# A change to a kernel

A Trainium2 kernel in raw Bass. Each change is traced through the code before it is run; then its result is given, and at the end why.

## The inputs

The reference program's inputs, by name, type and shape:

~~~text
x: float32 [64, 64, 1024]
cond_512: float32 [64, 128]
L0_cond_weights: float32 [4, 64, 64, 3]
L0_cond_biases: float32 [4, 64]
L0_cond_mod_w: float32 [4, 64, 128]
L0_cond_mod_b: float32 [4, 64]
L0_attn_Lambda_ri: float32 [64, 2]
L0_attn_p_ri: float32 [64, 2]
L0_attn_q_ri: float32 [64, 2]
L0_attn_Vc_ri: float32 [64, 64, 2]
L0_attn_Ct_ri: float32 [1, 64, 2]
L0_attn_Bp: float32 [64, 1]
L0_attn_D: float32 [1]
L0_attn_log_step: float32 [1]
L0_cond2_weights: float32 [4, 64, 64, 3]
L0_cond2_biases: float32 [4, 64]
L0_cond2_mod_w: float32 [4, 64, 128]
L0_cond2_mod_b: float32 [4, 64]
L0_ffn_W_base: float32 [1024, 1024]
L0_ffn_b_base: float32 [1024]
L0_ffn_W_router: float32 [8, 1024]
L0_ffn_A: float32 [8, 16, 1024]
L0_ffn_B: float32 [8, 1024, 16]
~~~

## The kernel

This version passes the check below. Parts that the changes do not touch are left out, as marked.

~~~python
import itertools
from contextlib import ExitStack
import numpy as np
import concourse.bass as bass
from concourse import mybir
F32 = mybir.dt.float32
FR = mybir.dt.float32r
I32 = mybir.dt.int32
U32 = mybir.dt.uint32
ALU = mybir.AluOpType
ACT = mybir.ActivationFunctionType
AX = mybir.AxisListType
B, C, L = 64, 64, 1024
P = 128
SD = 128
NL, KW = 4, 3
TILES = B // 2
# ... lines 18 to 22 left out
H = L // 2
# ... lines 24 to 43 left out
SPUN = 3
# ... lines 45 to 126 left out
def build(nc, d, out):
    with ExitStack() as ctx:
        def sb(name, shape, dt=F32, c=ctx):
            return c.enter_context(nc.sbuf_tensor(name, shape, dt))
        def sem(name):
            return ctx.enter_context(nc.semaphore(name))
        sh = Shared()
        sh.psum = [ctx.enter_context(nc.psum_tensor(f"psum{i}", [P, 2, 512], F32)) for i in range(4)]
# ... lines 135 to 205 left out
    for n, (to, s, k, frm, i) in enumerate(edge_pairs()[4 * half:4 * half + 4]):
        ins = nc.gpsimd.tensor_copy(sh.xe[to, :, s, k], xg[frm, :, s, i])
# ... lines 208 to 216 left out
    for to, s, k, frm, i in edge_pairs():
        ins = nc.scalar.activation(sh.xe[to, :, s, k], xg[frm, :, s, i], ACT.Copy)
# ... lines 219 to 222 left out
        ins = nc.tensor.matmul(bank[:, 0:EB * 10], sh.m0f[:, e // 2, q, :], sh.xe[:, :, :, 2 * q:2 * q + 5],
                               start=q == 0, stop=q == 1)
# ... lines 225 to 228 left out
        ins = nc.tensor.matmul(bank[:, 0:EB * 8], sh.em1[:, e // 2, q, :], sh.ae[:, :, :, q:q + 4], start=q == 0, stop=q == 1)
# ... lines 230 to 233 left out
        ins = nc.tensor.matmul(bank[LOW, 0:EB * 12], sh.em2[:, e // 2, q, :],
                               view(flat4(sh.de), q, (18, EB), (11, 2), (1, 6)), start=q == 0, stop=q == 1)
# ... lines 236 to 239 left out
        ins = nc.tensor.matmul(bank[LOW, 0:EB * 4], sh.em3[:, e // 2, q, :], sh.ee[:, :, :, q:q + 2], start=q == 0, stop=q == 2)
# ... lines 241 to 248 left out
def edge_scale(nc, ve, sh, e, src):
# ... lines 250 to 253 left out
    nc.vector.tensor_tensor(sh.xg[:, :, :], src, sh.tabs[:, e // 2, T_IN, g:g + EB].unsqueeze(2).to_broadcast([P, EB, 8]),
                            ALU.mult).then_inc(sh.edge_scaled, 1)
    nc.vector.tensor_scalar(sh.apadf[:, :, :], sh.tabs[:, e // 2, T_B1, g:g + EB].unsqueeze(2).to_broadcast([P, EB, 4]),
                            -1.0, None, ALU.mult)
def edge_ve0(nc, ve, sh, e, bank):
    V, c, g = nc.vector, e // 2, EB * (e % 2)
# ... lines 260 to 269 left out
def edge_pads(nc, eng, sh, e):
# ... lines 271 to 275 left out
    pool.tensor_tensor(sh.apad_l[:, c, g:g + EB, :], sh.apadf[:, :, :], sh.apad_h[:, c, g:g + EB, :].bitcast(F32),
                       ALU.subtract).then_inc(sh.apad_ready, 1)
def edge_pads_first(nc, ve, sh):
    V = nc.vector
# ... lines 280 to 282 left out
    V.tensor_tensor(sh.apad_l[:, 0, 0:EB, :], sh.apadf[:, :, :], sh.apad_h[:, 0, 0:EB, :].bitcast(F32),
                    ALU.subtract).then_inc(sh.apad_ready, 1)
# ... lines 285 to 293 left out
    V, g = nc.vector, EB * (e % 2)
# ... lines 295 to 299 left out
    ins = V.tensor_tensor(corner, corner, sh.tabs[:, e // 2, T_C0:T_C0 + 2, g:g + EB].rearrange("p s b -> p b s"), ALU.add)
# ... lines 301 to 310 left out
    V = nc.vector
# ... lines 312 to 315 left out
        ins = V.tensor_tensor(view(flat4(sh.ee), 1, (8, EB), (3, 2), (1, 3), rows=half), prod[:, :, :, odd:6:2],
                              edge_tab(sh, e, T_B3, 3, LOW), ALU.add)
    ins.then_inc(sh.edge_mid, 1)
def edge_ve3(nc, ve, sh, e, bank):
    V, c, g = nc.vector, e // 2, EB * (e % 2)
# ... lines 321 to 324 left out
        ins = V.tensor_scalar(sh.vfix[half, c, g:g + EB, :], prod[:, :, :, odd], sh.vec[LOW, 1, c, 3:4], None, ALU.add)
    ins.then_inc(sh.vfix_ready, 1)
def program(nc, d, out, sb, sem, sh):
# ... lines 328 to 336 left out
    xs_h = sb("xs_h", [P, 2, H + 2], FR)
    xs_l = sb("xs_l", [P, 2, H + 2], FR)
# ... lines 339 to 343 left out
    vbuf = sb("vbuf", [P, 2 * H + 2 * Q])
    v3 = vbuf[:, 0:2 * H].rearrange("p (b n) -> p b n", b=2)
    by_odd = vbuf[:, 2 * H:].rearrange("p (m b) -> p b m", b=2)
    u_h = sb("u_h", [P, KT, 2, C], FR)
    u_l = sb("u_l", [P, KT, 2, C], FR)
    u_spun = [view(t, 0, (512, 2), (32, 2), (64, 8), (1, 32)) for t in (u_h, u_l)]
# ... lines 350 to 364 left out
    xr = sb("xr", [P, 2, H])
# ... lines 366 to 369 left out
    xo = sb("xo", [P, L])
    s_odd = xo[:, 0:3 * P].rearrange("p (j b c) -> p j b c", j=3, b=2)
    s_sum = xo[:, H:H + 3 * P].rearrange("p (j b c) -> p j b c", j=3, b=2)
# ... lines 373 to 379 left out
    s_spun = [view(t, 0, (32, 2), (64, 6), (1, 32)) for t in (s_h, s_l)]
    s_runs = view(s_in, 0, (32, 2), (64, 6), (1, 32))
    u_runs = view(xo, 0, (512, 2), (256, 2), (32, 8), (1, 32))
    hwT_h, hwT_l = s_h[:, 0, :], s_h[:, 1, :]
    with ExitStack() as early:
        def tb(name, shape, dt=F32):
# ... lines 386 to 470 left out
    x1w_in = sem("x1w_in")
    y1_hi, y1_lo, step1_done, c1_hi, c1_lo = sem("y1_hi"), sem("y1_lo"), sem("step1_done"), sem("c1_hi"), sem("c1_lo")
    step2_done, blur = sem("step2_done"), sem("blur")
# ... lines 474 to 480 stand in the diff
    u_hi, u_lo = sem("u_hi"), sem("u_lo")
    odd_out, sum_ready, s_hi, s_lo = sem("odd_out"), sem("sum_ready"), sem("s_hi"), sem("s_lo")
    s4_both, s4_done, x1_both, x1_ready = sem("s4_both"), sem("s4_done"), sem("x1_both"), sem("x1_ready")
# ... lines 484 to 487 left out
    bt_in, bt_hi, bt_lo, bbase_in = sem("bt_in"), sem("bt_hi"), sem("bt_lo"), sem("bbase_in")
    ps_step, ps_p = psum[0][:, 0, :], psum[0][:, 1, :]
    ps_q = psum[1]
# ... lines 491 to 496 left out
    thirds = [(ps_p[:, 0:W3RD], 0, W3RD), (ps_q[:, 0, 0:W3RD + 2], W3RD, W3RD + 2),
              (ps_q[:, 1, 0:W3RD], 2 * W3RD + 2, W3RD)]
    sums = [(ps_p[:, ER + E:W3RD], 0, W3RD - ER - E)] + [(ps, o - ER - E, n) for ps, o, n in thirds[1:]]
    def at(g, n=1, i=0):
        return n * g + i + 1
    def here(*tiles_):
        return all(0 <= g <= LAST for g in tiles_)
    def place(g):
        return g // TILES, g % TILES
# ... lines 506 to 518 left out
    def by_thirds(k):
        return k >= TILES - 2
    def parts(k, m):
        return TILES - 2 + 3 * (k - TILES + 2) + m + 1
    def style(i, stage):
        return i == STYLE_TURN + stage
    def group(g):
        return g // (TILES // 2) if g % (TILES // 2) == 0 else None
    ps_late = ps_q[:, 1, :]
    ps_style, ps_demod = (ps_step, ps_late), (ps_p, ps_late)
    ps_beta = (ps_q[:, 0, :], ps_late)
    ps_ssm, ps_toep = ps_q[:, 1, :], ps_q[:, :, :]
    def tail(r):
        return bass.AP(tensor=kcol.tensor, offset=kcol.offset + 1 - r, ap=[list(kcol.ap[0]), [1, 2], [2, P]])
    def fold(buf, sums):
        slots, tasks = iter(range(8)), []
        for to, half, terms in sums:
            spare = [buf[half, P * n:P * n + P].rearrange("p (c o) -> p c o", c=2) for n in itertools.islice(slots, len(terms) - 1)]
            tasks.append((to, [(w, f, at_) for (w, f), at_ in zip(terms, [to] + spare)]))
        return tasks
    def fold1():
        return fold(xr[:, :, :].rearrange("p q n -> p (q n)"),
# ... lines 541 to 549 left out
    def by_blocks(g):
        return here(g) and TILES < g < LAST
# ... lines 552 to 555 left out
    def spun(g):
        return here(g) and SPUN <= g < TILES
    def turned_f(g):
        return u_f if by_blocks(g) else ps_x
    def first(g):
        return here(g) and place(g)[0] == 0
# ... lines 562 to 565 left out
    def blurred(engine, queue, c):
        queue.wait_ge(w3_in, 32)
        for k, to in enumerate((r_f[:, c, :, :], r_t[:, 0, :, :], r_t[:, 1, :, :])):
            engine.tensor_tensor(to, w3T[:, c, k, :].unsqueeze(1).to_broadcast([P, TAPS, C]),
                                 blurc[:, k, :].unsqueeze(2).to_broadcast([P, TAPS, C]), ALU.mult).then_inc(r_terms, 1)
# ... lines 571 to 575 left out
    with nc.Block() as block:
        @block.sync
        def _(sp):
# ... lines 579 to 603 left out
            def spin(g):
                sp.wait_ge(tr_done, at(g))
                sp.dma_start(sh.spin, xo[:, :]).then_inc(spin_out, 16)
                sp.wait_ge(spin_out, 16 * (g - SPUN + 1))
                sp.wait_ge(s4_done, at(g - 1))
                for t in range(4):
                    src = bass.AP(tensor=sh.spin.tensor, offset=sh.spin.offset + 2 * P * t, ap=[[L, 32], [32 * L, 4], [1, 2 * P]])
                    sp.dma_start(xo[32 * t:32 * t + 32, :].rearrange("p (f n) -> p f n", f=4), src).then_inc(u_land, 16)
            def body(i):
                if spun(i - 1):
                    spin(i - 1)
                if first(i - 2):
                    _, t = place(i - 2)
                    sp.wait_ge(x1_ready, t + 1)
                    for b in range(2):
                        sp.dma_start(x1d[one(t), :, b, :].rearrange("t (q c) n -> (t c) q n", q=2), xr[C * b:C * b + C, :, :])\
# ... lines 620 to 638 left out
                if second(i - 1):
                    _, t = place(i - 1)
                    if t == 0:
                        sp.wait_ge(x1_out, 32 * TILES)
                    else:
                        sp.wait_ge(xo_ready, t)
                    for b in range(2):
                        sp.dma_start(xr[C * b:C * b + C, :, :], x1d[one(t), :, b, :].rearrange("t (q c) n -> (t c) q n", q=2))\
# ... lines 647 to 659 left out
                if first(i - 1):
# ... lines 661 to 663 left out
                    sp.dma_start(xr[:, :, :], d["x_row"][one(t), :, :, :].rearrange("t p q n -> (t p) q n")).then_inc(xr_in, 16)
# ... lines 665 to 667 left out
                    from_dram()
                if chunk(i):
                    n = i - CHUNK_TURN
                    if n:
                        sp.wait_ge(w_lo, n)
                    sp.dma_start(wst[:, :], d["ffn"][:, n * CHUNK:(n + 1) * CHUNK]).then_inc(wst_in, 16)
                if turn_is(i, TILES):
                    sp.wait_ge(s_lo, TILES)
                    sp.dma_start(xo[:, :], d["ffn_B"]).then_inc(bt_in, 16)
                if second(i - 1):
                    _, t = place(i - 1)
                    if t == 0:
                        sp.wait_ge(bt_lo, 1)
# ... lines 681 to 686 left out
            def ends(g):
                sp.wait_ge(x1_out, 32 * (TILES // 2 if g == 0 else TILES))
                sp.wait_ge(sh.edge_laid, 2 + g)
                for s in range(2):
                    for b in range(2):
                        src = x1d[16 * g:16 * g + 16, :, b, (H - 4) * s:(H - 4) * s + 4].rearrange("t p n -> p t n")
                        sp.dma_start(sh.xg[:, b:EB:2, 4 * s:4 * s + 4], src).then_inc(sh.edge_in, 16)
            iterations(sp, body)
            sp.wait_ge(out_done, 16 * (TILES - 1) + 16 * len(sums))
        @block.gpsimd
        def _(pool):
            G = nc.gpsimd
            G.memset(zero[:, :], 0.0).then_inc(zero_set, 1)
            G.memset(flat4(sh.xe), 0.0)
            G.memset(flat4(sh.de), 0.0)
            G.memset(flat4(sh.ee), 0.0)
            G.memset(flat4(sh.em1), 0.0).then_inc(sh.edge_pads, 1)
            for t in (xs_h, xs_l):
                G.memset(t[:, :, 0:1].bitcast(F32), 0.0)
            for o in (0, 7 * C):
                G.memset(vm_ff[:, :, o:o + C], 0.0)
            for t in (as_h, as_l):
                ins = G.memset(t[:, :, Q:Q + 1].bitcast(F32), 0.0)
            ins.then_inc(pads_ready, 1)
            pool.wait_ge(pads_ready, 1)
            def squares(c):
                pool.wait_ge(wT1_in if c else wT_in, 16)
                w = wT[:, c, :, :, :].rearrange("p l k o -> p (l k o)")
                G.tensor_tensor(wsq[:, c, :, :, :].rearrange("p l k o -> p (l k o)"), w, w, ALU.mult).then_inc(wsq_step, 1)
            def square_sums(c):
                pool.wait_ge(wsq_step, 2 * c + 1)
                G.tensor_tensor(wsq[:, c, :, 0, :], wsq[:, c, :, 0, :], wsq[:, c, :, 1, :], ALU.add).then_inc(wsq_step, 1)
            def square_sums_end(c):
                pool.wait_ge(wsq_step, 2 * c + 2)
                for h in range(2):
                    ins = G.tensor_tensor(wsqT[:, c, :, h, :], wsq[:, c, :, 0, :], wsq[:, c, :, 2, :], ALU.add)
# ... lines 723 to 725 left out
            def tap_sums(c):
                pool.wait_ge(fold_in, 32)
                for l, s in enumerate(summed(c)):
                    for h in range(2):
                        ins = G.tensor_tensor(wsum[:, l, c, h, :], s[:, 0, :], s[:, 1, :], ALU.add)
                ins.then_inc(wsum_step, 1)
            def tap_sums_end(c):
                pool.wait_ge(wsum_step, 2 * c + 1)
                for l, s in enumerate(summed(c)):
                    for h in range(2):
                        ins = G.tensor_tensor(wsum[:, l, c, h, :], wsum[:, l, c, h, :], s[:, 2, :], ALU.add)
                ins.then_inc(wsum_step, 1)
            def mats_low(c):
                pool.wait_ge(mats_hi, 2 * c + 1)
                G.tensor_tensor(cm_l[c][:, :, :], cmf[:, c, :, :], cm_h[c][:, :, :].bitcast(F32), ALU.subtract)\
                    .then_inc(mats_lo, 1)
            def pairs_low(c):
                pool.wait_ge(mats_hi, 2 * c + 2)
                G.tensor_tensor(m0_l[c][:, :, :], m0f[:, c, :, :], m0_h[c][:, :, :].bitcast(F32), ALU.subtract).then_inc(mats_lo, 1)
            def r_low(c):
                pool.wait_ge(r_hi, c + 1)
                G.tensor_tensor(r_l[:, c, :, :], r_f[:, c, :, :], r_h[:, c, :, :].bitcast(F32), ALU.subtract).then_inc(r_lo, 1)
# ... lines 748 to 750 left out
            blurred(G, pool, 0)
# ... lines 752 to 756 left out
            def folded(n, tasks):
                pool.wait_ge(em_first, n)
                pool.wait_ge(in_lo, 1)
                for r in range(1, KW):
                    for to, terms in tasks:
                        if r < len(terms):
                            ins = G.tensor_tensor(to, to, terms[r][2], ALU.add)
# ... lines 764 to 767 left out
            def combined(g):
                pool.wait_ge(pair_out, at(g, 2, 1))
                pool.wait_ge(third_out, at(g, 2, 1))
                G.tensor_tensor(v3[:, :, 1:H:2], v3[:, :, 1:H:2], by_odd, ALU.subtract).then_inc(v3_odd, 1)
                pool.wait_ge(v3_odd, at(g, 2, 0))
                G.tensor_tensor(v3[:, :, 1:H - 1:2], v3[:, :, 1:H - 1:2], v3[:, :, 2:H:2], ALU.subtract).then_inc(v3_odd, 1)
                pool.wait_ge(v3_odd, at(g, 2, 1))
                G.tensor_tensor(v3[:, :, 0:H:2], v3[:, :, 0:H:2], by_odd, ALU.add).then_inc(v3_val, 1)
            def sum_low(g):
# ... lines 777 to 782 stand in the diff
            def pair_sums_low(g):
                pool.wait_ge(vs_hi, at(g))
                if g:
                    pool.wait_ge(third_done, at(g - 1, 2, 1))
                G.tensor_tensor(vs_l[:, :, :, :], vs_f, vs_h[:, :, :, :].bitcast(F32), ALU.subtract)\
                    .then_inc(vs_lo, 1)
            def inputs(g):
                pool.wait_ge(in_hi, at(g))
                G.tensor_tensor(xs_l[:, :, 1:H + 1], xin[:, :, :], xs_h[:, :, 1:H + 1].bitcast(F32), ALU.subtract).then_inc(in_lo, 1)
            def matrices_summed():
                G.tensor_tensor(ms_f[:, :], m0f[:, 1, 0, :], m0f[:, 1, 1, :], ALU.add).then_inc(ms_sum, 1)
            def matrices_low():
                pool.wait_ge(ms_hi, 1)
                G.tensor_tensor(ms_l[:, :], ms_f[:, :], ms_h[:, :].bitcast(F32), ALU.subtract).then_inc(ms_lo, 1)
            def input_differences(g):
                odd, even = xin[:, :, 1:H:2], xin[:, :, 0:H:2]
                pool.wait_ge(in_scaled, at(g))
                G.tensor_tensor(dif[:, :, 1:Q], xin[:, :, 1:H - 1:2], xin[:, :, 2:H:2], ALU.subtract).then_inc(dif_set, 1)
                pool.wait_ge(dif_set, nth(g, 2, 0))
                G.tensor_tensor(odd, odd, even, ALU.subtract).then_inc(dif_set, 1)
            def even_inputs_low(g):
                pool.wait_ge(z_hi, nth(g))
                G.tensor_tensor(z_l[:, :, :], xin[:, :, 0:H:2], z_h[:, :, :].bitcast(F32), ALU.subtract).then_inc(z_lo, 1)
            def differences_low(g):
                pool.wait_ge(in_hi, at(g))
                G.tensor_tensor(d_l[:, :, 0, :], dif[:, :, :], d_h[:, :, 0, :].bitcast(F32), ALU.subtract)
                G.tensor_tensor(d_l[:, :, 1, :], xin[:, :, 1:H:2], d_h[:, :, 1, :].bitcast(F32), ALU.subtract).then_inc(in_lo, 1)
            def column_sums_low(g):
                pool.wait_ge(as_hi, at(g))
                G.tensor_tensor(as_l[:, :, 0:Q], a_f[:, :, :], as_h[:, :, 0:Q].bitcast(F32), ALU.subtract)\
                    .then_inc(as_lo, 1)
            def body(i):
                if here(i) and not halved(i + 1):
                    pair_sums_low(i)
                if first(i - 1) and not spun(i - 1):
# ... lines 818 to 823 stand in the diff
                    _, t = place(i - 1)
                    pool.wait_ge(bbase_in, 16 * (t + 1))
                    pool.wait_ge(x1r_in, 32 * (t + 1))
                    G.tensor_tensor(xo[:, :].rearrange("p (n q) -> p n q", q=2), xr[:, :, :].rearrange("p q n -> p n q"),
                                    xo[:, :].rearrange("p (n q) -> p n q", q=2), ALU.add).then_inc(xo_ready, 1)
                if halved(i + 2):
# ... lines 830 to 835 stand in the diff
                        pool.wait_ge(xo_ready, place(i - 1)[1] + 1)
                for half in range(2):
                    for e in edges(i, 2 + half):
                        edge_lay(nc, pool, sh, e, half)
# ... lines 840 to 876 left out
        def _(act):
# ... lines 878 to 895 left out
            def terms_of(tasks):
                for to, terms in tasks:
# ... lines 898 to 934 left out
            def scaled1(g):
                c, t = place(g)
                if t == 0:
                    act.wait_ge(mid_ready, c + 1)
                    act.wait_ge(x1w_in, 16)
                for b in range(2):
                    ins = A(y1_h[:, :, b, :], x1w[:, c, :, :], ACT.Copy, scale=tab(c, t, b, T_S2))
                ins.then_inc(y1_hi, 1)
# ... lines 943 to 966 left out
            def inputs_high(g):
                act.wait_ge(in_scaled, at(g))
                A(xs_h[:, :, 1:H + 1], xin[:, :, :], ACT.Copy).then_inc(in_hi, 1)
            def even_inputs(g):
                act.wait_ge(in_scaled, at(g))
                A(z_h[:, :, :], xin[:, :, 0:H:2], ACT.Copy).then_inc(z_hi, 1)
                A(dif[:, :, 0:1], xin[:, :, 0:1], ACT.Copy, scale=-1.0).then_inc(dif_begin, 1)
            def differences_high(g):
# ... lines 975 to 977 left out
                A(d_h[:, :, 1, :], xin[:, :, 1:H:2], ACT.Copy).then_inc(in_hi, 1)
            def layer0_halved(g):
# ... lines 980 to 982 left out
                for b in range(2):
# ... lines 984 to 986 left out
                    if b == 0 and group(g) is not None:
# ... lines 988 to 998 left out
            def layer0(g):
# ... lines 1000 to 1003 left out
                for b in range(2):
# ... lines 1005 to 1007 left out
                    if b == 0 and group(g) is not None:
# ... lines 1009 to 1011 left out
                    A(a_f[:, b, 1:Q], ps_x[:, b, 2:H:2], ACT.Copy, scale=tab(c, t, b, T_S1)).then_inc(a_odd, 1)
                    A(by_parity(a_h, b), ps_x[:, b, :].rearrange("p (m r) -> p r m", r=2), ACT.Copy, scale=tab(c, t, b, T_S1))\
                        .then_inc(a_hi, 1)
            def pads(g):
# ... lines 1016 to 1018 left out
                for to, pad in ((a_h, sh.apad_h), (a_l, sh.apad_l)):
                    whole = to[:, :, :].rearrange("p b n -> p (b n)")
# ... lines 1021 to 1023 left out
            def row_ends(g):
                c, t = place(g)
                act.wait_ge(v3_val, at(g))
                if group(g) is not None:
                    act.wait_ge(sh.vfix_ready, group(g) + 1)
                A(v3[:, :, 0:H:H - 1], sh.vfix[:, c, batches(t), :], ACT.Copy).then_inc(v3_fix, 1)
            def pair_evacuated(g, b):
# ... lines 1031 to 1034 left out
                A(view(vbuf, H * b, (2 * H + b - H * b, 2), (2, Q)), ps_pair.rearrange("p (r m) -> p r m", r=2), ACT.Identity,
                  scale=tab(c, t, b, T_S4), bias=tab(c, t, b, T_BETA)).then_inc(pair_out, 1)
            def third_evacuated(g):
                c, t = place(g)
                act.wait_ge(third_done, at(g, 2, 1))
                for b in range(2):
                    A(v3[:, b, 1:H:2], ps_third[:, Q * b:Q * b + Q], ACT.Identity, scale=tab(c, t, b, T_S4),
                      bias=tab(c, t, b, T_BETA4)).then_inc(third_out, 1)
            def turned(g):
# ... lines 1044 to 1046 left out
                A(u_h[:, :, :, :].rearrange("m k b c -> m b k c"), turned_f(g)[:, :, :].rearrange("m b (k c) -> m b k c", c=C),
                  ACT.Copy).then_inc(u_hi, 1)
            def landed(g):
                act.wait_ge(u_land, 64 * (g - SPUN + 1))
                for q in range(2):
                    ins = A(u_spun[0][:, q], u_runs[:, q], ACT.Copy)
                ins.then_inc(u_hi, 1)
            def first_turns():
                scaled1(0)
# ... lines 1056 to 1062 left out
                scaled1(1)
# ... lines 1064 to 1073 left out
                scaled1(2)
                edge_double_first(nc, act, sh, ps_p)
# ... lines 1076 to 1085 left out
            def body(i):
# ... lines 1087 to 1090 left out
                    if here(i):
                        pair_evacuated(i, 0)
                    turned(i - 1)
                elif spun(i - 1):
# ... lines 1095 to 1100 stand in the diff
                    if turn_is(i, 1):
                        toeplitz()
                    if here(i):
                        pair_evacuated(i, 0)
# ... lines 1105 to 1109 left out
                if first(i - 1) and not spun(i - 1):
                    act.wait_ge(sum_ready, at(i - 1))
                    A(s_h[:, :, :].rearrange("m j (b c) -> m j b c", b=2), s_sum, ACT.Copy).then_inc(s_hi, 1)
                if turn_is(i, 1):
                    toeplitz_differences()
                if halved(i + 1):
                    composed_out(i + 1)
# ... lines 1117 to 1122 stand in the diff
                    A(bt_h, xo[:, :], ACT.Copy, scale=LORA).then_inc(bt_hi, 1)
# ... lines 1124 to 1130 stand in the diff
                    inputs(i + 2)
                if by_blocks(i):
                    row_ends(i)
# ... lines 1134 to 1139 left out
                if here(i) and not by_blocks(i) and not spun(i):
# ... lines 1141 to 1166 left out
        def _(ve):
# ... lines 1168 to 1173 left out
            def per_channel(i, c):
                return vec[:, i, c, :].unsqueeze(2).to_broadcast([P, NL, B])
# ... lines 1176 to 1193 left out
            def scales(c):
# ... lines 1195 to 1200 left out
                V.tensor_tensor(T[T_B1], D[1], vec[:, 1, c, 0:1].to_broadcast([P, B]), ALU.mult).then_inc(beta_ready, 1)
                V.tensor_tensor(T[T_S1], D[0], D[1], ALU.mult)
                link(V.tensor_copy(T[T_S4], D[3]))
            def shifts(c):
                T = [tabs[:, c, i, :] for i in range(NTAB)]
                V.tensor_tensor(T[T_B2], sty[:, c, 2, :], vec[:, 1, c, 1:2].to_broadcast([P, B]), ALU.mult)
                V.memset(tabs[:, c, T_C0:T_C0 + 2, :], 0.0)
                link(V.tensor_tensor(T[T_B3], sty[:, c, 3, :], vec[:, 1, c, 2:3].to_broadcast([P, B]), ALU.mult))
# ... lines 1209 to 1211 left out
            def through(c, l):
# ... lines 1213 to 1219 left out
                else:
                    link(V.tensor_tensor(x_, x_, vec[:, 1, c, 3:4].to_broadcast([P, B]), ALU.add))
# ... lines 1222 to 1229 left out
            def state_vectors():
# ... lines 1231 to 1237 left out
                for xr_, xim, re, im, nim in XS:
                    V.scalar_tensor_tensor(out=re, in0=yv[:, :, 1], scalar=xim, in1=re, op0=ALU.mult, op1=ALU.add)
                    last = V.scalar_tensor_tensor(out=nim, in0=yv[:, :, 0], scalar=xim, in1=im, op0=ALU.mult,
                                                  op1=ALU.subtract)
# ... lines 1242 to 1244 left out
            def state_halves():
                ve.wait_ge(roles_in, 32)
                for k, v in enumerate((va, vb)):
                    V.tensor_tensor(vbd[:, k, :, :], v[:, :, :].rearrange("p a b -> p (a b)").unsqueeze(1).to_broadcast([P, 2, 8]),
                                    mask.unsqueeze(2).to_broadcast([P, 2, 8]), ALU.mult)
# ... lines 1250 to 1290 left out
            def times(re, im, ar, ai, br, bi):
# ... lines 1292 to 1295 left out
                V.tensor_tensor(re, cx[:, 12, :], cx[:, 13, :], ALU.subtract)
                link(V.tensor_tensor(im, cx[:, 14, :], cx[:, 15, :], ALU.add))
            def transfer():
# ... lines 1299 to 1315 left out
                for c in range(2):
                    last = V.tensor_tensor(Y[10 + c], F[0][c], Y[8 + c], ALU.subtract)
# ... lines 1318 to 1335 left out
            def toeplitz():
                ve.wait_ge(kcol_ready, 1)
                V.tensor_tensor(tdif[:, 0, :], kcol[:, 0:L:2], kcol[:, 1:L + 1:2], ALU.subtract)
                V.tensor_tensor(tdif[:, 1, :], kcol[:, 2:L + 2:2], kcol[:, 1:L + 1:2], ALU.subtract).then_inc(tdif_ready, 1)
                ve.wait_ge(tail_hi, 1)
                for r in range(2):
                    ins = V.tensor_tensor(sh.tail_l[:, r, :, :], tail(r), sh.tail_h[:, r, :, :].bitcast(F32), ALU.subtract)
                ins.then_inc(toep_lo, 1)
                ve.wait_ge(toep_hi, 1)
                V.tensor_tensor(toep_l[:, 0, :], kcol[:, 1:L + 1:2], toep_h[:, 0, :].bitcast(F32), ALU.subtract).then_inc(toep_lo, 1)
            def toeplitz_differences():
                ve.wait_ge(tdif_ready, 1)
                ve.wait_ge(toep_hi, 2)
# ... lines 1349 to 1355 stand in the diff
                        ins = V.tensor_scalar(y1_h[:, :, b, :], x1w[:, c, :, :], tabs[:, c, T_S2, batch(t, b)], None, ALU.mult)
                    ins.then_inc(y1_hi, 1)
                ve.wait_ge(y1_hi, at(g))
                for b in range(2):
                    ins = V.scalar_tensor_tensor(out=y1_l[:, :, b, :], in0=x1w[:, c, :, :], scalar=tabs[:, c, T_S2, batch(t, b)],
                                                 in1=y1_h[:, :, b, :].bitcast(F32), op0=ALU.mult, op1=ALU.subtract)
                ins.then_inc(y1_lo, 1)
            def composed1(g):
                c, t = place(g)
                ve.wait_ge(c1_hi, at(g))
                for b in range(2):
                    ins = V.scalar_tensor_tensor(out=c1_l[:, :, b, :], in0=ps_taps[:, :, b, :],
                                                 scalar=tabs[:, c, T_S3, batch(t, b)], in1=c1_h[:, :, b, :].bitcast(F32),
                                                 op0=ALU.mult, op1=ALU.subtract)
# ... lines 1370 to 1376 left out
            def composed2(g):
                for b in range(2):
                    ve.wait_ge(vm_hi, at(g, 2, b))
                    V.tensor_tensor(vm_l[:, b, :], vm_ff[:, b, :], vm_h[:, b, :].bitcast(F32), ALU.subtract).then_inc(vm_lo, 1)
            def layer0_halved(g):
                c, t = place(g)
                for b in range(2):
# ... lines 1384 to 1386 left out
                    V.tensor_tensor(y, y, shared[:, b, :].unsqueeze(1).to_broadcast([P, 2, Q]), ALU.add).then_inc(y_sum, 1)
                for b in range(2):
                    ve.wait_ge(a_hi, at(g, 2, b))
                    V.scalar_tensor_tensor(out=by_parity(a_l, b), in0=ps_x[:, b, :].rearrange("p (r m) -> p r m", r=2),
                                           scalar=tabs[:, c, T_S1, batch(t, b)], in1=by_parity(a_h, b).bitcast(F32),
                                           op0=ALU.mult, op1=ALU.subtract).then_inc(a_lo, 1)
                ve.wait_ge(a_odd, at(g, 2, 1))
                for b in range(2):
                    ins = V.scalar_tensor_tensor(out=a_f[:, b, :], in0=ps_x[:, b, Q:H], scalar=tabs[:, c, T_S1, batch(t, b)],
                                                 in1=a_f[:, b, :], op0=ALU.mult, op1=ALU.add)
                ins.then_inc(as_sum, 1)
            def layer0(g):
# ... lines 1399 to 1402 left out
                for b in range(2):
                    ve.wait_ge(a_hi, at(g, 2, b))
                    V.scalar_tensor_tensor(out=by_parity(a_l, b), in0=ps_x[:, b, :].rearrange("p (m r) -> p r m", r=2),
                                           scalar=tabs[:, c, T_S1, batch(t, b)], in1=by_parity(a_h, b).bitcast(F32),
                                           op0=ALU.mult, op1=ALU.subtract).then_inc(a_lo, 1)
                ve.wait_ge(a_odd, at(g, 2, 1))
                for b in range(2):
                    ins = V.scalar_tensor_tensor(out=a_f[:, b, :], in0=ps_x[:, b, 1:H:2],
# ... lines 1411 to 1413 left out
            def turned(g):
                ve.wait_ge(u_hi, at(g))
                V.tensor_tensor(u_l[:, :, :, :].rearrange("m k b c -> m b k c"),
                                turned_f(g)[:, :, :].rearrange("m b (k c) -> m b k c", c=C),
                                u_h[:, :, :, :].rearrange("m k b c -> m b k c").bitcast(F32), ALU.subtract).then_inc(u_lo, 1)
            def turn(g, n0, n1):
                if n0 == 0:
                    ve.wait_ge(v3_fix, at(g))
                    ve.wait_ge(u_lo, at(g - 1))
                for n in range(n0, n1):
                    frm, to = slice(32 * (n % 4), 32 * (n % 4) + 32), slice(32 * (n // 4), 32 * (n // 4) + 32)
                    ins = V.transpose(u_f[to, :, :].rearrange("p b (k n) -> p b k n", n=P)[:, :, :, frm],
                                      v3[frm, :, :].rearrange("p b (k n) -> p b k n", n=P)[:, :, :, to])
                if n1 == 16:
# ... lines 1428 to 1441 stand in the diff
                if group(g) is not None:
# ... lines 1443 to 1449 stand in the diff
                ins.then_inc(tr_done, 1)
            def even_and_odd(g):
                V.tensor_copy(s_odd.rearrange("m j b c -> m b j c"),
                              ps_x[:, :, :].rearrange("m b (j q c) -> m b j q c", q=2, c=C)[:, :, 0:3, 0, :]).then_inc(odd_out, 1)
                ve.wait_ge(odd_out, at(g))
                V.tensor_tensor(s_sum.rearrange("m j b c -> m b j c"),
                                ps_x[:, :, :].rearrange("m b (j q c) -> m b j q c", q=2, c=C)[:, :, 0:3, 1, :],
                                s_odd.rearrange("m j b c -> m b j c"), ALU.add).then_inc(sum_ready, 1)
            def residual_begin(g):
                ve.wait_ge(xr_in, 16 * (g + 1))
                ve.wait_ge(s4_tail, at(g))
# ... lines 1461 to 1470 stand in the diff
            def router_begin(k):
                g = GATE * k
                ve.wait_ge(pe_gate, k + 1)
                V.tensor_copy(logit[:, :], ps_p[:, ER:ER + E])
                V.max(top[:, :], ps_p[:, ER:ER + E]).then_inc(gate_step, 1)
                ve.wait_ge(gate_step, g + 1)
                V.max_index(topi[:, :], top[:, :], logit[:, :]).then_inc(gate_step, 1)
            def router_end(k):
                g = GATE * k
                w1, e_ = ps_p[:, ER:ER + E], gate[:, 1:2]
# ... lines 1481 to 1491 left out
                V.scalar_tensor_tensor(out=hw[:, :].rearrange("p (e r) -> p e r", r=R),
                                       in0=ps_p[:, 0:ER].rearrange("p (e r) -> p e r", r=R), scalar=gate[:, 3:4],
                                       in1=wexp[:, 0, :].unsqueeze(2).to_broadcast([P, E, R]),
                                       op0=ALU.mult, op1=ALU.mult).then_inc(hw_ready, 1)
            def lora(k):
# ... lines 1497 to 1499 left out
                V.tensor_tensor(hwT_l, ps_hwT, hwT_h.bitcast(F32), ALU.subtract).then_inc(hwT_lo, 1)
# ... lines 1501 to 1511 left out
            def first_turns():
# ... lines 1513 to 1524 left out
                scaled1(0)
# ... lines 1526 to 1534 left out
                scaled1(1)
                edge_ve0(nc, ve, sh, 0, ps_p)
# ... lines 1537 to 1546 left out
                edge_ve1(nc, ve, sh, 0, ps_p)
                twiddles()
                scaled1(2)
# ... lines 1550 to 1552 left out
                edge_ve2(nc, ve, sh, 0, ps_p)
                edge_ve3(nc, ve, sh, 0, ps_p)
# ... lines 1555 to 1561 left out
            def crowded(i):
                return bool(edges(i, 1)) or turn_is(i, 5) or any(style(i, k) for k in (-3, 0, 1, 2))
# ... lines 1564 to 1584 left out
            def body(i):
                if here(i - 1) and not spun(i - 1):
                    turned(i - 1)
                if first(i - 1) and not spun(i - 1):
# ... lines 1589 to 1593 left out
                if here(i + 2):
                    scaled1(i + 2)
                if turn_is(i, 1):
                    toeplitz_differences()
                if chunk(i - 1):
# ... lines 1599 to 1601 left out
                    V.tensor_tensor(wt_l[:, o], wst[:, :], wt_h[:, o].bitcast(F32), ALU.subtract).then_inc(w_lo, 1)
                if turn_is(i, TILES + 1):
                    ve.wait_ge(bt_hi, 1)
                    V.scalar_tensor_tensor(out=bt_l, in0=xo[:, :], scalar=LORA, in1=bt_h.bitcast(F32),
                                           op0=ALU.mult, op1=ALU.subtract).then_inc(bt_lo, 1)
# ... lines 1607 to 1616 stand in the diff
                    inserted(i)
                if by_blocks(i):
                    turn(i, 0, 4)
                if second(i - 1):
                    router_begin(place(i - 1)[1])
                if by_blocks(i):
                    turn(i, 4, 10)
                if second(i - 1):
                    router_end(place(i - 1)[1])
                if here(i + 1):
# ... lines 1627 to 1638 stand in the diff
                if second(i - 1):
                    output(place(i - 1)[1])
            first_turns()
# ... lines 1642 to 1644 left out
        def _(pe):
            def product(to, parts, first_, last):
                ins = None
                for n, (stat_h, stat_l, mov_h, mov_l) in enumerate(parts):
                    end = last and n == len(parts) - 1
                    nc.tensor.matmul(to, stat_h, mov_h, start=first_ and n == 0, stop=False, skip_group_check=True)
                    nc.tensor.matmul(to, stat_h, mov_l, start=False, stop=False, skip_group_check=True)
                    ins = nc.tensor.matmul(to, stat_l, mov_h, start=False, stop=end, skip_group_check=True)
# ... lines 1653 to 1707 left out
            def layer0(g):
# ... lines 1709 to 1712 left out
                if g in (0, TILES):
                    pe.wait_ge(mats_lo, 2 * c + 2)
                pe.wait_ge(in_lo, at(g))
                for b in range(2):
                    product(ps_x[:, b, :], [(m0_h[c][:, q, :], m0_l[c][:, q, :], xs_h[:, b, q:q + H], xs_l[:, b, q:q + H])
                                            for q in range(2)], True, True).then_inc(l0_done, 1)
            def step1(g):
                c, _ = place(g)
                if g in (0, TILES):
# ... lines 1722 to 1728 left out
            def step2(g):
                c, _ = place(g)
                if g in (0, TILES):
# ... lines 1732 to 1765 left out
            def s4_rows(g, k):
                if spun(g):
                    return [view(t, 512 * (k % 2) + P * (k // 2), (1, P)) for t in (u_h, u_l)]
                return rows(k)
            def s4(g, i):
                pe.wait_ge(pair_out, at(g + 1, 2, 1))
                if g == 0:
# ... lines 1773 to 1793 stand in the diff
                                    for j in js], js[0] == 0, False)
            def ffn_by_parts(g):
                ps, o, w = thirds[0]
                pe.wait_ge(u_hi, at(g))
                for j in range(KT):
                    for wt in (wt_h, wt_l):
                        nc.tensor.matmul(ps, rows(j)[0], wt[:, WCOLS * j + o:WCOLS * j + o + w], start=j == 0 and wt is wt_h,
                                         stop=False, skip_group_check=True)
                pe.wait_ge(u_lo, at(g))
# ... lines 1803 to 1821 left out
            def first_turns():
# ... lines 1823 to 1825 left out
                edge_pe0(nc, pe, sh, 0, ps_p)
# ... lines 1827 to 1832 left out
                edge_pe1(nc, pe, sh, 0, ps_p)
# ... lines 1834 to 1842 left out
                edge_pe2(nc, pe, sh, 0, ps_p)
                layer0(1)
                pe.wait_ge(folds, 2)
                edge_pe3(nc, pe, sh, 0, ps_p)
# ... lines 1847 to 1852 left out
            def body(i):
                if here(i):
                    if first(i - 2):
# ... lines 1856 to 1863 left out
                for k, stage in enumerate((edge_pe0, edge_pe1, edge_pe2, edge_pe3)):
                    for e in edges(i, 4 + k):
                        if i - 2 < TILES:
                            pe.wait_ge(x1_ready, i - 1)
                        else:
                            pe.wait_ge(out_ready, i - 1 - TILES)
                        stage(nc, pe, sh, e, ps_late)
                if any(style(i, k) for k in (-3, -2, 3, 4, 5)):
                    pe.wait_ge(x1_ready, i - 1)
# ... lines 1873 to 1879 left out
                if here(i + 1):
                    if here(i - 1) and not by_blocks(i - 1) and not spun(i - 1):
                        pe.wait_ge(u_lo, at(i - 1))
                        if first(i - 1):
                            pe.wait_ge(sum_ready, at(i - 1))
                    layer0(i + 1)
                if spun(i - 1) and here(i + 2):
                    pe.wait_ge(blur, at(i + 1))
                    step1(i + 2)
                if first(i - 1):
                    if i > 1:
                        pe.wait_ge(x1_ready, i - 1)
# ... lines 1892 to 1894 left out
                if second(i - 1):
# ... lines 1896 to 1898 left out
                    else:
                        pe.wait_ge(u_lo, at(i - 1))
                    if t == 0:
                        pe.wait_ge(x1_ready, TILES)
# ... lines 1903 to 1909 left out
                if here(i + 2) and not spun(i - 1):
# ... lines 1911 to 1913 left out
                if second(i - 1):
# ... lines 1915 to 1937 left out
                    else:
                        ffn(2, range(KT // 2, KT))
                        pe.wait_ge(hwT_lo, t + 1)
                        if turn_is(i, TILES + 1):
# ... lines 1942 to 1945 left out
                if here(i) and not by_blocks(i) and not spun(i):
# ... lines 1947 to 1975 left out
~~~

## The check

Each version is built for the chip and then run in the instruction-level simulator with its race detector on. The run must end, and the outputs must be finite and agree with the reference within bounds. A version can fail by a data race, a semaphore race, a deadlock, NaN or inf, wrong values, a read of memory that it has not written, or a refusal by the build. The simulator fills memory that was never written with NaN and refuses most reads of bytes that still belong to an earlier tile.

## Change 1, to the kernel above

~~~diff
--- before.py
+++ after.py
@@ -474,7 +474,7 @@
     pair_done, pair_out, third_done, third_out = sem("pair_done"), sem("pair_out"), sem("third_done"), sem("third_out")
     v3_odd, v3_val, v3_fix, tr_done = sem("v3_odd"), sem("v3_val"), sem("v3_fix"), sem("tr_done")
     in_scaled = sem("in_scaled")
-    spin_out, u_land = sem("spin_out"), sem("u_land")
+    spin_out, u_land, odd_lo = sem("spin_out"), sem("u_land"), sem("odd_lo")
     ms_sum, ms_hi, ms_lo = sem("ms_sum"), sem("ms_hi"), sem("ms_lo")
     z_hi, z_lo, dif_set, dif_begin = sem("z_hi"), sem("z_lo"), sem("dif_set"), sem("dif_begin")
     y_sum, shared_done, shared_out = sem("y_sum"), sem("shared_done"), sem("shared_out")
@@ -777,6 +777,11 @@
                 pool.wait_ge(s_hi, at(g))
                 G.tensor_tensor(s_l[:, :, :].rearrange("m j (b c) -> m j b c", b=2), s_sum,
                                 s_h[:, :, :].rearrange("m j (b c) -> m j b c", b=2).bitcast(F32), ALU.subtract).then_inc(s_lo, 1)
+            def landed(g):
+                pool.wait_ge(u_hi, at(g))
+                G.tensor_tensor(u_spun[1][:, 1], u_runs[:, 1], u_spun[0][:, 1].bitcast(F32), ALU.subtract).then_inc(odd_lo, 1)
+                pool.wait_ge(s_hi, at(g))
+                G.tensor_tensor(s_spun[1], s_runs, s_spun[0].bitcast(F32), ALU.subtract).then_inc(s_lo, 1)
             def pair_sums(g):
                 pool.wait_ge(vm_lo, at(g, 2, 1))
                 G.tensor_tensor(vs_f, vm_f[:, :, :, 0, :], vm_f[:, :, :, 1, :], ALU.add).then_inc(vs_sum, 1)
@@ -818,6 +823,8 @@
                     sum_low(i - 1)
                 if here(i):
                     combined(i)
+                if spun(i - 1):
+                    landed(i - 1)
                 if halved(i + 2):
                     input_differences(i + 2)
                 if second(i - 1):
@@ -830,6 +837,8 @@
                     even_inputs_low(i + 2)
                 if any(edges(i, n) for n in (2, 3)) or 2 <= i <= 6:
                     pool.wait_ge(v3_val, at(i))
+                    if spun(i - 1):
+                        pool.wait_ge(s_lo, at(i - 1))
                     if halved(i + 2):
                         pool.wait_ge(z_lo, nth(i + 2))
                     if second(i - 1):
@@ -1095,6 +1104,8 @@
                     if here(i):
                         act.wait_ge(tr_done, at(i - 1))
                         pair_evacuated(i, 0)
+                    if here(i + 2):
+                        scaled1(i + 2)
                 else:
                     if here(i - 1):
                         turned(i - 1)
@@ -1117,6 +1128,8 @@
                 if here(i):
                     pair_evacuated(i, 1)
                     third_evacuated(i)
+                if spun(i - 1):
+                    landed(i - 1)
                 if turn_is(i, TILES + 1):
                     act.wait_ge(s4_done, TILES)
                     act.wait_ge(bt_in, 16)
@@ -1124,7 +1137,6 @@
                 if here(i + 1):
                     layer0(i + 1)
                 if spun(i - 1):
-                    landed(i - 1)
                     act.wait_ge(sum_ready, at(i - 1))
                     A(s_spun[0], s_runs, ACT.Copy).then_inc(s_hi, 1)
                 if halved(i + 2):
@@ -1349,7 +1361,7 @@
                 V.tensor_tensor(toep_l[:, 1:3, :], tdif[:, :, :], toep_h[:, 1:3, :].bitcast(F32), ALU.subtract).then_inc(toep_lo, 1)
             def scaled1(g):
                 c, t = place(g)
-                if g > 2:
+                if g > 2 and not spun(g - 3):
                     if t == 0:
                         ve.wait_ge(mid_ready, c + 1)
                     for b in range(2):
@@ -1428,14 +1440,10 @@
                     ins.then_inc(tr_done, 1)
             def landed(g):
                 ve.wait_ge(u_land, 64 * (g - SPUN + 1))
+                ve.wait_ge(s_lo, at(g - 1))
                 V.tensor_tensor(s_runs, u_runs[:, 0, :, 0:6], u_runs[:, 1, :, 0:6], ALU.add).then_inc(sum_ready, 1)
-                ve.wait_ge(sum_ready, at(g))
                 ve.wait_ge(u_hi, at(g))
-                for q in range(2):
-                    ins = V.tensor_tensor(u_spun[1][:, q], u_runs[:, q], u_spun[0][:, q].bitcast(F32), ALU.subtract)
-                ins.then_inc(u_lo, 1)
-                ve.wait_ge(s_hi, at(g))
-                V.tensor_tensor(s_spun[1], s_runs, s_spun[0].bitcast(F32), ALU.subtract).then_inc(s_lo, 1)
+                V.tensor_tensor(u_spun[1][:, 0], u_runs[:, 0], u_spun[0][:, 0].bitcast(F32), ALU.subtract).then_inc(u_lo, 1)
             def spin(g):
                 c, t = place(g)
                 ve.wait_ge(v3_val, at(g))
@@ -1443,7 +1451,10 @@
                     ve.wait_ge(sh.vfix_ready, group(g) + 1)
                 V.tensor_copy(v3[:, :, 0:H:H - 1], sh.vfix[:, c, batches(t), :]).then_inc(v3_fix, 1)
                 ve.wait_ge(v3_fix, at(g))
-                ve.wait_ge(s_lo, at(g - 1))
+                if spun(g - 1):
+                    ve.wait_ge(odd_lo, g - SPUN)
+                else:
+                    ve.wait_ge(s_lo, at(g - 1))
                 for b in range(2):
                     ins = V.transpose(view(xo, 32 * b, (256, 4), (64, 4), (1, 32)),
                                       v3[:, b, :].rearrange("p (n t x) -> p t n x", t=4, x=32))
@@ -1461,10 +1472,20 @@
                 V.tensor_tensor(xr[:, :, 3 * P:H], ps_tail.rearrange("p (q n) -> p q n", q=2), xr[:, :, 3 * P:H], ALU.add)\
                     .then_inc(x1_tail, 1)
                 ve.wait_ge(x1_tail, at(g))
+                if spun(g):
+                    return
                 ve.wait_ge(s4_both, at(g))
                 V.tensor_tensor(xr[:, :, :], ps_p.unsqueeze(1).to_broadcast([P, 2, H]), xr[:, :, :], ALU.add)\
                     .then_inc(x1_both, 1)
             def residual_end(g):
+                if spun(g):
+                    ve.wait_ge(s4_both, at(g))
+                    V.tensor_tensor(xr[:, :, :], ps_q[:, :, :], xr[:, :, :], ALU.add).then_inc(x1_both, 1)
+                    ve.wait_ge(x1_both, at(g))
+                    ve.wait_ge(s4_done, at(g))
+                    V.tensor_tensor(xr[:, :, :], ps_p.unsqueeze(1).to_broadcast([P, 2, H]), xr[:, :, :], ALU.add)\
+                        .then_inc(x1_ready, 1)
+                    return
                 ve.wait_ge(x1_both, at(g))
                 ve.wait_ge(s4_done, at(g))
                 V.tensor_tensor(xr[:, :, :], ps_q[:, :, :], xr[:, :, :], ALU.add).then_inc(x1_ready, 1)
@@ -1607,10 +1628,10 @@
                 row_ends(i)
                 if second(i - 1):
                     inserted(i)
+                if spun(i - 1):
+                    landed(i - 1)
                 if here(i + 1):
                     layer0(i + 1)
-                if spun(i - 1):
-                    landed(i - 1)
                 if spun(i):
                     spin(i)
                 if not second(i - 1):
@@ -1627,12 +1648,12 @@
                     composed2(i + 1)
                 if first(i - 1):
                     residual_begin(i - 1)
-                    if crowded(i) and here(i + 2):
+                    if (crowded(i) or spun(i - 1)) and here(i + 2):
                         composed1(i + 2)
                     residual_end(i - 1)
                 if second(i - 1):
                     lora(place(i - 1)[1])
-                if here(i + 2) and not (first(i - 1) and crowded(i)):
+                if here(i + 2) and not (first(i - 1) and (crowded(i) or spun(i - 1))):
                     composed1(i + 2)
                 if by_blocks(i):
                     turn(i, 10, 16)
@@ -1773,21 +1794,27 @@
                     pe.wait_ge(toep_lo, 1)
                 if spun(g):
                     pe.wait_ge(u_lo, at(g))
+                    pe.wait_ge(odd_lo, g - SPUN + 1)
                 product(ps_tail, [(*s4_rows(g, 7 - r), sh.tail_h[:, r, :, :].rearrange("p q n -> p (q n)"),
                                    sh.tail_l[:, r, :, :].rearrange("p q n -> p (q n)")) for r in range(2)], True, True)\
                     .then_inc(s4_tail, 1)
-                pe.wait_ge(s_lo, at(g))
                 if g == 0:
                     pe.wait_ge(toep_lo, 3)
-                for to, done, tb, stat in ((ps_p, s4_both, 0, None), (ps_q[:, 0, :], None, 1, 0), (ps_q[:, 1, :], s4_done, 2, 1)):
+                both = (ps_p, None, 0)
+                phases = ((ps_q[:, 0, :], 0, 1), (ps_q[:, 1, :], 1, 2))
+                for to, stat, tb in ((*phases, both) if spun(g) else (both, *phases)):
+                    if stat is None:
+                        pe.wait_ge(s_lo, at(g))
                     if stat == 1:
                         edges_read(i)
                     for j in range(3):
                         st = (s_h[:, j, :], s_l[:, j, :]) if stat is None else s4_rows(g, 2 * j + stat)
                         n = H - P * j
                         ins = product(to[:, P * j:H], [(*st, toep_h[:, tb, 0:n], toep_l[:, tb, 0:n])], j == 0, j == 2)
-                    if done is not None:
-                        ins.then_inc(done, 1)
+                    if stat == 1:
+                        ins.then_inc(s4_both if spun(g) else s4_done, 1)
+                    if stat is None:
+                        ins.then_inc(s4_done if spun(g) else s4_both, 1)
             def ffn(n, js=range(KT)):
                 ps, o, w = thirds[n]
                 return product(ps, [(*rows(j), wt_h[:, WCOLS * j + o:WCOLS * j + o + w], wt_l[:, WCOLS * j + o:WCOLS * j + o + w])
~~~

### Trace

1. Hunks in order.
- New semaphore `odd_lo`.
- Pool gains `landed(g)`: the odd half of `u_l`, and `s_l`.
- Pool body calls it after `combined(i)`, and waits `s_lo` before edge work.
- ACT takes `scaled1(i + 2)` (`y1_h`) in the spun branch.
- ACT `landed` moves ahead of `layer0(i + 1)`; the `s_hi` copy stays behind it.
- VE skips the `y1_h` write when `spun(g - 3)`.
- VE `landed` keeps the sum and the even half of `u_l`, and gains a wait on `s_lo`.
- VE `spin` waits `odd_lo` instead of `s_lo`.
- The residual for spun tiles adds `ps_q` first, then `ps_p`.
- VE `landed` moves before `layer0`; `composed1` moves between the residual halves.
- PE `s4` runs `ps_q` phases before `ps_p` for spun tiles, with `s4_both`/`s4_done` exchanged.

2. Counts for `odd_lo`. Spun tiles are 3 to 31. Pool `landed(3)` brings it to 1, and PE waits `g - SPUN + 1` = 1. `spin(4)` waits `g - SPUN` = 1, the increment of tile 3. At g = 31, PE waits 29 and `spin(31)` waits 28. `spin(3)` takes the else branch, `s_lo` at 3. All counts agree, and only Pool increments this semaphore.

3. Does the split of `u_l` cover what PE reads? `u_spun` is (512,2),(32,2),(64,8),(1,32), so index 1 is columns 512 to 1023. `s4_rows` reads `512 * (k % 2) + P * (k // 2)`. The tail uses k = 7 and 6, so both halves are needed first; PE waits `u_lo` and `odd_lo` before it. Pool operands are SBUF, three free dimensions, fp32 in and float32r out, the same form as other Pool subtractions.

4. Can Pool or ACT overwrite `u_h`, `u_l`, `s_h` or `s_l` while `s4(g-1)` reads them? SP `spin` waits `s4_done, at(g - 1)` before the DMAs that raise `u_land`; ACT waits `u_land`, and Pool waits `u_hi`. For a spun predecessor `s4_done` is now attached to the `ps_p` product, the last of the loop. For tile 2 it is attached to `stat == 1`, also last. PE matmuls complete in program order, so the increment covers every earlier read, including `s_h` in the moved phase.

5. Overwrite of `xo` by `spin(i)`. Readers of tile i-1's landed data are ACT (`u_hi`), Pool (`odd_lo`, after `u_hi`) and VE itself (the sum and the even subtraction). VE's own reads precede `V.tensor_copy(...v3_fix)` and the wait on it, which completes after them on the strict queue. `odd_lo` closes the other two.

6. Tile 31 has no later `spin`. SP at i = 32 does `sp.wait_ge(s_lo, TILES)` and then overwrites `xo` with `ffn_B`. Formerly VE made `s_lo` after all its own reads. Now Pool makes it after `s_hi`, and `s_hi` needs `sum_ready`, which VE raises before its even-half read of `xo`. Does anything order that last read? ACT issues `s_hi` after `layer0(i + 1)` = tile 33. The halving matrices are built only from `m0f[:, 1, ...]`, which suggests tile 33 is halved. In that form VE raises `y_sum` on sums in `ps_x` after `landed(31)` in its queue, and ACT needs those sums before `a_h`. That gives the VE read, `y_sum`, ACT, `s_hi`, Pool `s_lo`, SP. The definition of `halved` and ACT's wait are left out, but the data flow demands that wait.

7. The life of `s_in`. VE writes `s_runs`; ACT and Pool read it. The next write waits `s_lo, at(g - 1)`, which covers Pool, and Pool's wait on `s_hi` covers ACT. It cannot lie in the `u_runs` columns, because the old code read all `u_runs` after writing `s_runs`. Its line is left out, so an alias with another buffer written between the sum and the later `s_lo` cannot be excluded.

8. The removed `ve.wait_ge(sum_ready, at(g))` served VE's old `s_l` subtraction. The next VE instruction reads `u_runs` and `u_h`, not `s_runs`, so nothing is left unguarded.

9. `scaled1` on ACT. At i = 4 it writes tile 6, at i = 32 tile 34. Past g = 2 VE skips exactly g = 6 to 34, so each tile has one writer. `y1_h` of tile g-1 is free once step 1 of g-1 is done; ACT evacuated `c1_h` of that tile in the previous body from the finished product. PE could run step 1 only after `y1_lo`, so VE's read of `y1_h` is covered too. Increments change owner at 6 through that chain, and at 35 after VE's wait for 35. At g = 32, ACT waits `mid_ready` 2, which VE formerly awaited even earlier in the same body.

10. Deadlock trip at i = 10. VE `scaled1(12)` waits ACT, which waits `tr_done` of tile 9 (VE body 9) and PE's pair of tile 10. ACT evacuates, then Pool `combined(10)` runs. SP lands tile 9, ACT raises `u_hi`, Pool raises `odd_lo`, and VE adds and subtracts. VE's `s_lo` wait is for tile 8, from Pool body 9. ACT `layer0(11)` waits PE, which issues it before `s4(9)`. Then `s_hi` and `s_lo` release PE's `ps_p` phase. No cycle is seen in the printed waits.

11. PSUM. Are `ps_q` banks free now that they are written first? PE waits `x1_ready, i - 1` = g before `s4(g)`, so both residual reads of tile g-1 are done. `edges_read(i)` still precedes `ps_q[:, 1, :]`. Users of `ps_q[:, 0, :]` through `ps_beta` have reader waits in omitted lines; the printed lines give no unordered read. PE no longer learns from `u_lo` that VE `layer0` is done, but `layer0` reads `ps_x`, not `ps_q`.

12. Residual. For a spun tile VE adds `ps_tail`, waits `x1_tail`, runs `composed1(i + 2)`, waits `s4_both`, adds `ps_q`, waits `x1_both`, waits `s4_done`, and adds `ps_p`. Each semaphore rises once per tile. `composed1` needs step 1 of i+2, issued before `s4` on PE, and ACT's `c1_h`. Both conditions for calling it are complementary, so it runs once. The sum is only reordered in fp32.

13. Weighing. No certain fault was met. The riskiest new access is SP's write of `xo` at turn 32 against VE's even-half read, closed by ACT's `s_hi` standing after halved `layer0(33)`. Residual doubt lies in the unseen placement of `s_in` and the readers of `ps_beta`. The forecast is a pass.

Verdict before the run: it passes the check (chance of passing: 75 in 100).

### Result

The version failed with a data race.

~~~text
RaceCondition: Single-core race (core 0)
WRITE(xo) without proper synchronization with prior op READ(xo) which is DVE instruction #873, but this WRITE is only synchronized with DVE instructions through #872. The current op is SDMA packets on HWDGE queue of SP (qSPDynamicHW) engines 0,1,2,3,4,5,6,7,8,9,10,11,12,13,14,15 (#458 on engine 0).
Prior Instruction I-8072 : DVE TensorTensor wait:S[u_hi]>=32 out=[dt.float32r@u_l_set:[[1024, 128], [32, 2], [64, 8], [1, 32]]] in=[dt.float32@xo_set:[[1024, 128], [1, 512]], dt.float32@u_h_set:[[1024, 128], [32, 2], [64, 8], [1, 32]]] op=AluOpType.subtract  update:S[u_lo]++1
Current Instruction I-795 :  SP DMACopy wait:S[s_lo]>=32 out=[dt.float32@xo_set:[[1024, 128], [1, 1024]]] in=[dt.float32@in_ffn_B_dram_set:[[1024, 128], [1, 1024]]] queue=qSPDynamicHW mode=Copy oob_is_err=True cce_op=AluOpType.bypass single_packet=False ant_dge_precooked=True  update:S[bt_in]+=16
~~~

## Trying a fix

The message sets SP's load of `ffn_B` into `xo`, waiting `s_lo` >= 32, against DVE #873, a read of `xo` that raises `u_lo`. That read is the even-half subtraction in `landed(31)`. The wait reaches DVE only through #872. Pool raises `s_lo` to 32 after `s_hi`, which ACT raises after `sum_ready`, and VE raises that before the subtraction. Before the change VE made `s_l` itself, after both halves of `u_l`; moving it to Pool broke the cover. Step 6 asked about this read but closed it with a `y_sum` chain that the message shows does not hold. SP needs the completion of VE's subtraction: `u_lo` at `at(31)` = 32 = `TILES`. Pool's odd-half read already precedes its `s_lo`. Earlier tiles overwrite `xo` from VE's own queue, behind its wait on `v3_fix`, so this load is the only printed place with the slip.

~~~diff
--- before.py
+++ after.py
@@ -674,4 +674,5 @@
                 if turn_is(i, TILES):
                     sp.wait_ge(s_lo, TILES)
+                    sp.wait_ge(u_lo, TILES)
                     sp.dma_start(xo[:, :], d["ffn_B"]).then_inc(bt_in, 16)
                 if second(i - 1):
~~~

`u_lo` rises once per tile on VE, so 32 means that #873 has finished, and the kept `s_lo` wait covers Pool. No deadlock is seen: SP has already issued the tile 31 landing, and VE's subtraction needs only `u_land`, `u_hi` and `s_lo` of tile 30. The remaining risk is a second fault after turn 32, in the handover of `u_l`, `s_l` or `y1_h`. The printed waits on `s4_done` and `y1_hi` suggest that these hold. Chance of passing: 87 in 100.

The patched version passed the check.

The run confirms that VE's subtraction for tile 31 was the read left uncovered; the patched version was not run on a chip. `sp.wait_ge(u_lo, TILES)` cures the fault and keeps the whole change. It gives up only an early `ffn_B` load beside that subtraction. The forecast's "needs only `u_land`, `u_hi` and `s_lo` of tile 30" lists the waits in `landed`; VE's queue also puts it behind earlier waits such as that in `scaled1(34)`.

## Why change 1 failed

A count covers another engine's read only if its increment, or one that it depends on, comes after that read. Before the change VE's own queue gave this: `s_lo` stood last in `landed`, behind every `u_runs` read. Earlier tiles also have a following `spin`, whose `tr_done` SP awaits; tile 31 has none.

The Trainium skill's architecture overview says that engines are independent and that unsynchronised access to the same memory is a real hazard. A chip can be harmed: a late subtraction would read `ffn_B` data. Whether timing hides it there is not run.

The trace in hindsight. Step 6 went wrong. It found the exact pair and the lost order, then closed it with `halved`, "which suggests tile 33 is halved", and with a `y_sum` wait on ACT that "the data flow demands". Neither was printed. That `ms_f` is built from `m0f[:, 1, ...]` does not say which tiles use it. The message shows that no such VE order reached SP; likely tile 33 does not take that form.

An accidental chain through another tile's layer 0 needed proof, not inference. The subtraction's own increment, `u_lo`, was printed, and no printed SP wait before this load named it.

Step 13 repeated the error by calling this access closed and placing the remaining doubt in `s_in` and `ps_beta`. Recounted, the numbers in steps 2 and 9 hold: `odd_lo` reaches 29 at tile 31, and tiles 6 to 34 have one `y1_h` writer. The argument of step 5 holds for tiles with a following `spin`.

To carry over. When an increment moves to another engine, take every wait on that semaphore, the last trip's buffer reuse above all, and check that the new chain still covers each access the old engine made before incrementing. Close such a gap only with an order that the code shows.
